# A change to a kernel

A Trainium2 kernel in raw Bass. Each change is traced through the code before it is run; then its result is given, and at the end why.

## The inputs

From the reference program:

~~~python
kernel_name = 'mk_sandwich_d1_jaxref_r8_5f4898'
~~~

The reference program's inputs, by name, type and shape:

~~~text
L0_attn_hidden_states: float32 [8, 256, 256]
L0_attn_in_proj_w: float32 [10304, 256]
L0_attn_conv_w: float32 [6144, 4]
L0_attn_conv_b: float32 [6144]
L0_attn_dt_bias: float32 [64]
L0_attn_A_log: float32 [64]
L0_attn_D: float32 [64]
L0_attn_norm_w: float32 [4096]
L0_attn_out_proj_w: float32 [256, 4096]
L0_ffn_gate_w: float32 [8, 256]
L0_ffn_expert_fc1: float32 [8, 176, 256]
L0_ffn_expert_fc2: float32 [8, 176, 256]
L0_ffn_expert_proj: float32 [8, 256, 176]
L0_ffn_shared_fc1: float32 [704, 256]
L0_ffn_shared_fc2: float32 [704, 256]
L0_ffn_shared_proj: float32 [256, 704]
L0_ffn_shared_gate_w: float32 [1, 256]
~~~

## The kernel

This version passes the check below. Parts that the changes do not touch are left out, as marked.

~~~python
import concourse.bass as bass
from concourse import mybir
from contextlib import ExitStack
def mamba_moe_sandwich_kernel(nc, x_d, wx_d, wz_d, wo_d, par_d, wdt_d, dtb_d, alog_d,
                              wf_d, wg_d, sq_const_d, mask_d, tie_d, l_const_d, r_const_d, f_hot_d, out_d):
    fp32, f32r, bf16 = mybir.dt.float32, mybir.dt.float32r, mybir.dt.bfloat16
    ALU = mybir.AluOpType
    ACT = mybir.ActivationFunctionType
    AX = mybir.AxisListType
    NBATCH, SEQ, HID = 8, 256, 256
    TOK = NBATCH * SEQ
    TILES = TOK // 128
    KH = HID // 128
    GROUPS, HPG, P = 8, 8, 64
    HEADS = GROUPS * HPG
    CT = HPG * P // 128
    CONVT = CT + 2
    TAPS = 4
    PAIRS = NBATCH // 2
    UT = 2 * SEQ
# ... lines 21 to 26 left out
    FT = 17
    CROWS = PARTS * ROUTES
    CHUNKS = TOK // UT
# ... lines 30 to 37 left out
    with outer:
        def sem(name):
            return outer.enter_context(nc.semaphore(name))
        def need(eng, s, value):
            if isinstance(value, int) and value <= 0:
                return
            eng.wait_ge(s, value)
        cs_parts = nc.dram_tensor("cs_parts", (GROUPS, LROWS, NBATCH * BLK * 128), bf16, kind="Internal").ap()
# ... lines 46 to 53 left out
        ssq = sb("ssq", [128, TOK], fp32)
# ... lines 55 to 57 left out
        dt_sb = sb("dt_sb", [128, TILES, GROUPS, HPG], fp32)
# ... lines 59 to 115 left out
        with nc.Block() as block:
            @block.sync
            def _(sp):
# ... lines 119 to 128 left out
                for i in range(PARTS):
                    for g in range(GROUPS):
                        sp.dma_start(cs_parts[g, HPG * i:HPG * i + HPG, :],
                                     csp[i][HPG * g:HPG * g + HPG, :]).then_inc(s_scr, 16)
                sp.wait_ge(s_scr, 16 * PARTS * GROUPS)
            @block.gpsimd
            def _(pool):
                pool.memset(epsc[:, :], EPS).then_inc(s_ms, 1)
                pool.memset(ssq[:, :], 0.0).then_inc(s_ms, 1)
# ... lines 138 to 146 left out
            def _(dve):
# ... lines 148 to 156 left out
                for i in range(4):
# ... lines 158 to 161 left out
                    for t in range(a, b):
                        ins = dve.tensor_scalar(xn[:, t, :], x_v[:, t, :], mv[:, t, 0:1], rstd[:, t:t + 1],
                                                ALU.subtract, ALU.mult)
                    ins.then_inc(s_xn, 1)
                dve.wait_ge(s_wdt, 1)
                dve.tensor_tensor(wdt_lo[:, :, :], wdt_raw[:, :, :], wdt_hi[:, :, :].bitcast(fp32),
                                  ALU.subtract).then_inc(s_wdt, 1)
                for n in range(4 * KH):
                    i, k = n // KH, n % KH
                    dve.wait_ge(s_hi0, n + 1)
                    dve.tensor_tensor(xnT_lo[:, k, 512 * i:512 * i + 512], PS[:, n, :],
                                      xnT_hi[:, k, 512 * i:512 * i + 512].bitcast(fp32),
                                      ALU.subtract).then_inc(s_lo0, 1)
                v, e, w, lnw, r, q = dtw
                dve.wait_ge(s_dtp, 1)
                dve.tensor_tensor(v[:, :].rearrange("p (t h) -> p t h", h=HEADS),
                                  PS[:, 0:2, :].rearrange("p b (t h) -> p (b t) h", h=HEADS),
                                  dtb[:, :].unsqueeze(1).to_broadcast([128, TILES, HEADS]), ALU.add).then_inc(s_v, 1)
                dve.wait_ge(s_a, 2)
                dve.tensor_scalar(w[:, :], e[:, :], 1.0, None, ALU.add).then_inc(s_v, 1)
                dve.wait_ge(s_v, 2)
                dve.scalar_tensor_tensor(r[:, :], w[:, :], -1.0, e[:, :], ALU.add, ALU.subtract).then_inc(s_v, 1)
                dve.reciprocal(q[:, :], w[:, :]).then_inc(s_v, 1)
                dve.wait_ge(s_v, 4)
                dve.tensor_tensor(q[:, :], r[:, :], q[:, :], ALU.mult).then_inc(s_v, 1)
                dve.wait_ge(s_a, 3)
                dve.wait_ge(s_v, 5)
                dve.tensor_tensor(lnw[:, :], lnw[:, :], q[:, :], ALU.subtract).then_inc(s_v, 1)
                dve.wait_ge(s_v, 6)
                dt_flat = dt_sb[:, :, :, :].rearrange("p t g h -> p (t g h)")
                dve.scalar_tensor_tensor(dt_flat, v[:, :], 0.0, lnw[:, :], ALU.max, ALU.add).then_inc(s_v, 1)
                dve.wait_ge(s_v, 7)
                dve.wait_ge(s_a, 4)
                dve.scalar_tensor_tensor(r[:, :].rearrange("p (t h) -> p t h", h=HEADS),
                                         dt_flat.rearrange("p (t h) -> p t h", h=HEADS), -1.0,
                                         expA[:, :].unsqueeze(1).to_broadcast([128, TILES, HEADS]),
                                         ALU.mult, ALU.mult).then_inc(s_v, 1)
                psum = PS[0:HEADS, :, 0:BLK * 128]
                for i in range(PARTS - 1):
                    src = psum if i == 0 else csr[0][:, :].rearrange("p (b n) -> p b n", b=NBATCH)
                    dve.wait_ge(s_p, i + 1)
                    dve.tensor_tensor(csr[i][:, :].rearrange("p (b n) -> p b n", b=NBATCH), src,
                                      csp[i][:, :].rearrange("p (b n) -> p b n", b=NBATCH),
                                      ALU.subtract).then_inc(s_r, 1)
# ... lines 206 to 267 left out
        xT = sb("xT", [128, 2, CT, UT], fp32)
        BC = sb("BC", [128, 2, 2, UT], fp32)
        acc = sb("acc", [128, 3, UT], fp32)
# ... lines 271 to 273 left out
        sz = sb("sz", [128, CT, UT], fp32)
        y = sb("y", [128, 2, 2, SEQ], fp32)
        y2 = sb("y2", [128, 2, 2, SEQ], fp32)
        gy = sb("gy", [128, 2, 2, SEQ], fp32)
        g_hi = sb("g_hi", [128, CT, UT], f32r)
        g_lo = sb("g_lo", [128, CT, UT], f32r)
        a_done, z_done, t_done, cb_done = sem("a_done"), sem("z_done"), sem("t_done"), sem("cb_done")
        d_done, yt_done, o_done = sem("decay_done"), sem("yT_done"), sem("proj_done")
        t0_done, xs_done, zs_done = sem("tap3_done"), sem("conv_silu_done"), sem("z_silu_done")
        exp_done = sem("exp_done")
        sq_done, hi_done = sem("y_squared"), sem("g_hi_done")
        wx_hi_done, wz_hi_done, wo_hi_done, wo_scaled = sem("wx_hi_done"), sem("wz_hi_done"), sem("wo_hi_done"), sem("wo_scaled")
        cbm_done, conv_done, tap_link, m_done = sem("cb_masked"), sem("conv_done"), sem("tap_link"), sem("m_done")
        y_done, xdt_done, oacc_done = sem("y_done"), sem("xdt_done"), sem("proj_added")
        pa_done, pd_done = sem("conv_params_ready"), sem("skip_params_ready")
        ssq_link, gy_done, lo_done = sem("squares_added"), sem("gated_done"), sem("g_lo_done")
# ... lines 290 to 296 left out
        def groups(eng, body):
            body(0, False)
            with eng.Fori(1, GROUPS - 1) as g:
                body(g, False)
            body(GROUPS - 1, True)
        with nc.Block() as block:
            @block.sync
            def _(sp):
                def load_lr(g, q, b, bt):
                    need(sp, d_done, BLK * (bt - 2) + BLK)
# ... lines 307 to 318 left out
                def body(g, last):
                    for q in range(PAIRS):
                        u = PAIRS * g + q
# ... lines 322 to 324 left out
                        for b in range(2):
                            if not (last and q == PAIRS - 1):
                                nq = (q + 1) % PAIRS
                                load_lr(g + 1 if q == PAIRS - 1 else g, nq, b, 2 * u + b + 2)
# ... lines 329 to 340 left out
            def _(pe):
                def in_proj(bank, whi, wlo, c0, q, s):
                    n = 0
                    for lhs, rhs in ((whi, xnT_hi), (whi, xnT_lo), (wlo, xnT_hi)):
                        for k in range(KH):
                            mm = pe.matmul(PS[:, bank, :], lhs[:, k, c0:c0 + 128], rhs[:, k, UT * q:UT * q + UT],
# ... lines 347 to 349 left out
                def conv_in(g, q, v, k, free):
                    need(pe, *free)
                    pe.wait_ge(wx_lo_done, CONVT * g + k + 1)
                    in_proj(XBANK[k], wx_hi, wx_lo, 128 * k, q, a_done)
                def z_in(g, q, u, ct, free):
                    need(pe, *free)
                    pe.wait_ge(wz_lo_done, CT * g + ct + 1)
                    in_proj(ZBANK[ct], wz_hi, wz_lo, 128 * ct, q, z_done)
                def c_by_b(u, up, b, bt):
                    pe.wait_ge(xs_done, CONVT * u + 2)
                    if b == 0:
                        need(pe, oacc_done, KH * (u - 1))
                    else:
                        pe.wait_ge(cbm_done, bt)
                    t = SEQ * b
                    pe.matmul(PO[:, 0:256], BC[:, up, 0, t:t + 128], BC[:, up, 1, t:t + 256],
                              start=True, stop=True)
                    pe.matmul(PO[:, 256:384], BC[:, up, 0, t + 128:t + 256], BC[:, up, 1, t + 128:t + 256],
                              start=True, stop=True).then_inc(cb_done, 1)
                def decay(u, b, bt, n):
                    if n == 0:
                        pe.wait_ge(l_in[b], 16 * (u + 1))
                        pe.wait_ge(r_in[b], 64 * (u + 1))
                    need(pe, exp_done, BLK * bt + n)
                    blk = BORDER[n]
                    for s in range(2):
                        mm = pe.matmul(PS[:, 2 + s, :], L[:, b, s, 128 * blk:128 * blk + 128],
                                       R[:, b, min(blk, 1), s, :, :], start=True, stop=True)
                    mm.then_inc(d_done, 1)
                def turn_x(u, up, b, bt, c):
                    if c == 0:
                        pe.wait_ge(xs_done, CONVT * u + CONVT)
                    need(pe, xdt_done, 2 * bt + c)
                    t = SEQ * b + 128 * c
                    for ct in range(CT):
                        mm = pe.transpose(PT[:, 128 * ct:128 * ct + 128], xT[:, up, ct, t:t + 128], ident[:, :])
                    mm.then_inc(t_done, 1)
                def y_t(par, bt, half):
                    if half == 0:
                        pe.wait_ge(m_done, BLK * bt + BLK)
                        pe.wait_ge(xdt_done, 2 * bt + 2)
                    need(pe, y_done, 2 * bt + half)
                    for cc in range(2):
                        ct = 2 * half + cc
                        for c in range(2):
                            for s in range(2):
                                h = 2 * ct + s
                                lhs = xdt[:, par, c, h, :]
                                o = PS[P * s:P * s + P, 5, SEQ * cc + 128 * c:SEQ * cc + SEQ]
                                rhs = M[:, par, 0:2, h, :] if c == 0 else M[:, par, 2, h, :]
                                mm = pe.matmul(o, lhs, rhs, start=(c == 0), stop=(c == 1))
                    mm.then_inc(yt_done, 1)
                def project(g, u, m):
                    if m == 0:
                        pe.wait_ge(lo_done, 4 * u + 4)
                        pe.wait_ge(wo_lo_done, CT * g + CT)
                        pe.wait_ge(cbm_done, min(2 * u + 4, 2 * PAIRS * GROUPS) if isinstance(u, int) else 2 * u + 4)
                    else:
                        pe.wait_ge(oacc_done, KH * u + m)
                    for ct in range(CT):
                        for n, (lhs, rhs) in enumerate(((wo_hi, g_hi), (wo_hi, g_lo), (wo_lo, g_hi))):
                            mm = pe.matmul(PO, lhs[:, ct, 128 * m:128 * m + 128], rhs[:, ct, :],
                                           start=(ct == 0 and n == 0), stop=(ct == CT - 1 and n == 2))
                    mm.then_inc(o_done, 1)
                def body(g, last):
                    for q in range(PAIRS):
                        u = PAIRS * g + q
                        first = isinstance(u, int) and u == 0
                        ahead = not (last and q == PAIRS - 1)
                        gv, qv, v = (g + 1 if q == PAIRS - 1 else g), (q + 1) % PAIRS, u + 1
                        gu = g if q else g - 1
                        up = q % 2
# ... lines 422 to 429 stand in the diff
                            y_t(1, bt - 1, 0)
                        decay(u, 0, bt, 1)
                        if ahead:
                            conv_in(gv, qv, v, 1, done(u, 5) if first else zdone(u - 1, 3))
                        decay(u, 0, bt, 2)
                        turn_x(u, up, 0, bt, 0)
                        z_in(g, q, u, 0, done(u, 3) if first else zdone(u - 1, 2))
                        if not first:
                            y_t(1, bt - 1, 1)
# ... lines 439 to 467 stand in the diff
                y_t(1, end - 1, 1)
                project(GROUPS - 1, PAIRS * GROUPS - 1, 0)
                project(GROUPS - 1, PAIRS * GROUPS - 1, 1)
            @block.scalar
            def _(act):
                def tap3(g, v, k):
                    n = CONVT * v + k
                    act.wait_ge(a_done, n + 1)
                    act.wait_ge(pa_done, g + 1)
                    need(act, xs_done, n - 2)
                    act.activation(acc[:, k % 3, :], PS[:, XBANK[k], :], ACT.Identity,
                                   scale=par_a[:, TAPS * k + TAPS - 1:TAPS * k + TAPS],
                                   bias=par_a[:, TAPS * CONVT + k:TAPS * CONVT + k + 1]).then_inc(t0_done, 1)
                def conv_silu(vp, v, k):
                    act.wait_ge(conv_done, CONVT * v + k + 1)
                    if k < 2:
                        need(act, cb_done, 2 * v - 2)
                        dst = BC[:, vp, k, :]
                    else:
                        need(act, y_done, 4 * v - 5 + (k - 2) // 2)
                        dst = xT[:, vp, k - 2, :]
                    act.activation(dst, acc[:, k % 3, :], ACT.Silu).then_inc(xs_done, 1)
                def z_silu(u, ct):
                    act.wait_ge(z_done, CT * u + ct + 1)
                    need(act, gy_done, 4 * u - 1 + ct // 2)
                    act.activation(sz[:, ct, :], PS[:, ZBANK[ct], :], ACT.Silu).then_inc(zs_done, 1)
                def decay_exp(par, bt, n):
                    act.wait_ge(d_done, BLK * bt + n + 1)
                    need(act, yt_done, 2 * bt - 2)
                    act.activation(M[:, par, BORDER[n], :, :].rearrange("p h (s i) -> p s h i", s=2),
                                   PD.rearrange("p s (h i) -> p s h i", i=64), ACT.Exp).then_inc(exp_done, 1)
                def square(bt, half):
                    n = 2 * bt + half
                    act.wait_ge(y_done, n + 1)
                    need(act, ssq_link, 2 * n - 2)
                    act.activation(y2[:, half, :, :], y[:, half, :, :], ACT.Square).then_inc(sq_done, 1)
                def gated_hi(u, b, bt, half):
                    n = 2 * bt + half
                    act.wait_ge(gy_done, n + 1)
                    need(act, o_done, KH * u)
                    act.activation(g_hi[:, 2 * half:2 * half + 2, SEQ * b:SEQ * b + SEQ], gy[:, half, :, :],
                                   ACT.Copy).then_inc(hi_done, 1)
                def split_x(g, k):
                    act.wait_ge(s_raw, 48 * g + 16)
                    need(act, a_done, CONVT * PAIRS * g - CONVT + k + 1)
                    act.activation(wx_hi[:, :, 128 * k:128 * k + 128], wraw_x[:, :, 128 * k:128 * k + 128],
                                   ACT.Copy).then_inc(wx_hi_done, 1)
                def split_z(g, ct):
                    act.wait_ge(s_raw, 48 * g + 32)
                    need(act, z_done, CT * PAIRS * g - CT + ct + 1)
                    act.activation(wz_hi[:, :, 128 * ct:128 * ct + 128], wraw_z[:, :, 128 * ct:128 * ct + 128],
                                   ACT.Copy).then_inc(wz_hi_done, 1)
                def split_o(g, ct):
                    act.wait_ge(wo_scaled, CT * g + ct + 1)
                    need(act, o_done, KH * PAIRS * g)
                    act.activation(wo_hi[:, ct, :], wraw_o[:, ct, :], ACT.Copy).then_inc(wo_hi_done, 1)
                for k in range(CONVT):
                    split_x(0, k)
                for k in range(CONVT):
                    tap3(0, 0, k)
                    if k >= 2:
                        conv_silu(0, 0, k - 2)
                conv_silu(0, 0, CONVT - 2)
                conv_silu(0, 0, CONVT - 1)
                for ct in range(CT):
                    split_z(0, ct)
                def body(g, last):
                    for q in range(PAIRS):
                        u = PAIRS * g + q
                        first = isinstance(u, int) and u == 0
                        ahead = not (last and q == PAIRS - 1)
                        gv, v, vp = (g + 1 if q == PAIRS - 1 else g), u + 1, (q + 1) % 2
                        bt = 2 * u
                        decay_exp(0, bt, 0)
                        if ahead:
# ... lines 543 to 559 stand in the diff
                        if q == 3 and not last:
                            for k in range(3, CONVT):
                                split_x(g + 1, k)
# ... lines 563 to 607 stand in the diff
                    dve.wait_ge(cb_done, bt + 1)
                    need(dve, m_done, BLK * bt)
                    dve.tensor_tensor(cbm[:, :], PO[:, 0:BLK * 128], mask[:, :], ALU.mult).then_inc(cbm_done, 1)
                def conv(g, v, k):
                    n = CONVT * v + k
                    dve.wait_ge(t0_done, n + 1)
                    dve.wait_ge(pa_done, g + 1)
                    src = PS[:, XBANK[k], :].rearrange("p (b t) -> p b t", b=2)
                    dst = acc[:, k % 3, :].rearrange("p (b t) -> p b t", b=2)
                    for i, s in enumerate(range(1, TAPS)):
                        if i:
                            dve.wait_ge(tap_link, 2 * n + i)
                        dve.scalar_tensor_tensor(dst[:, :, s:SEQ], src[:, :, 0:SEQ - s],
                                                 par_a[:, TAPS * k + TAPS - 1 - s:TAPS * k + TAPS - s],
                                                 dst[:, :, s:SEQ], ALU.mult, ALU.add)\
                           .then_inc(conv_done if s == TAPS - 1 else tap_link, 1)
                def decay_cb(par, bt, n):
                    if n == 0:
                        dve.wait_ge(cbm_done, bt + 1)
                    dve.wait_ge(exp_done, BLK * bt + n + 1)
                    blk = BORDER[n]
                    dve.scalar_tensor_tensor(M[:, par, blk, :, :], M[:, par, blk, :, :], 1.0,
                                             cbm[:, 128 * blk:128 * blk + 128].unsqueeze(1).to_broadcast([128, HPG, 128]),
                                             ALU.min, ALU.mult).then_inc(m_done, 1)
                def add_skip(g, up, b, bt, half):
                    n = 2 * bt + half
                    dve.wait_ge(yt_done, n + 1)
                    dve.wait_ge(pd_done, g + 1)
                    need(dve, sq_done, n - 1)
                    need(dve, gy_done, n - 1)
                    for cc in range(2):
                        ct = 2 * half + cc
                        ins = dve.scalar_tensor_tensor(y[:, half, cc, :], xT[:, up, ct, SEQ * b:SEQ * b + SEQ],
                                                       par_d_sb[:, ct:ct + 1], PY[:, cc, :], ALU.mult, ALU.add)
                    ins.then_inc(y_done, 1)
                def scale_x(g, q, par, b, bt, c):
                    dve.wait_ge(t_done, 2 * bt + c + 1)
                    need(dve, yt_done, 2 * bt - 2)
                    t = 4 * q + 2 * b + c
                    dve.tensor_tensor(xdt[:, par, c, :, :], PT.rearrange("p (h e) -> p h e", h=HPG),
                                      dt_sb[:, t, g, :].unsqueeze(2).to_broadcast([128, HPG, P]),
                                      ALU.mult).then_inc(xdt_done, 1)
                def add_proj(q, u, m):
                    dve.wait_ge(o_done, KH * u + m + 1)
                    o = outT[:, m, UT * q:UT * q + UT]
                    dve.tensor_tensor(o, PO, o, ALU.add).then_inc(oacc_done, 1)
                def conv_params(g):
                    dve.wait_ge(s_par, 16 * g + 16)
                    need(dve, t0_done, CONVT * PAIRS * g)
                    need(dve, conv_done, CONVT * PAIRS * g)
                    dve.tensor_copy(par_a[:, :], praw[:, 0:PA]).then_inc(pa_done, 1)
                def skip_params(g):
                    dve.wait_ge(s_par, 16 * g + 16)
                    need(dve, y_done, 4 * PAIRS * g)
                    dve.tensor_copy(par_d_sb[:, :], praw[:, PA:PA + CT]).then_inc(pd_done, 1)
                conv_params(0)
                for k in range(CONVT):
                    conv(0, 0, k)
                def body(g, last):
                    for q in range(PAIRS):
                        u = PAIRS * g + q
                        first = isinstance(u, int) and u == 0
                        ahead = not (last and q == PAIRS - 1)
                        gv, v = (g + 1 if q == PAIRS - 1 else g), u + 1
                        up = q % 2
                        gy_, upy = (g if q else g - 1), 1 - up
                        bt = 2 * u
# ... lines 675 to 680 stand in the diff
                        if not first:
                            add_skip(gy_, upy, 1, bt - 1, 0)
                        decay_cb(0, bt, 1)
                        if ahead:
                            conv(gv, v, 1)
                        scale_x(g, q, 0, 0, bt, 0)
                        decay_cb(0, bt, 2)
                        if not first:
                            add_skip(gy_, upy, 1, bt - 1, 1)
                        if ahead:
                            conv(gv, v, 2)
                        scale_x(g, q, 0, 0, bt, 1)
                        bt = 2 * u + 1
                        if q == 0:
                            skip_params(g)
                        mask_cb(bt)
                        decay_cb(1, bt, 0)
# ... lines 698 to 718 stand in the diff
                    add_proj(PAIRS - 1, PAIRS * GROUPS - 1, m)
            @block.gpsimd
            def _(pool):
                def gate(u, q, b, bt):
                    for half in range(2):
                        n = 2 * bt + half
                        cts = slice(2 * half, 2 * half + 2)
                        ts = slice(SEQ * b, SEQ * b + SEQ)
                        pool.wait_ge(y_done, n + 1)
                        pool.wait_ge(zs_done, CT * u + 2 * half + 2)
                        need(pool, hi_done, n - 1)
# ... lines 730 to 743 stand in the diff
                    pool.tensor_tensor(wx_lo[:, :, n], wraw_x[:, :, n], wx_hi[:, :, n].bitcast(fp32),
                                       ALU.subtract).then_inc(wx_lo_done, 1)
                def split_z(g, ct):
                    pool.wait_ge(wz_hi_done, CT * g + ct + 1)
                    n = slice(128 * ct, 128 * ct + 128)
                    pool.tensor_tensor(wz_lo[:, :, n], wraw_z[:, :, n], wz_hi[:, :, n].bitcast(fp32),
                                       ALU.subtract).then_inc(wz_lo_done, 1)
                def scale_o(g):
                    pool.wait_ge(s_raw, 48 * g + 48)
                    pool.wait_ge(s_par, 16 * g + 16)
                    for ct in range(CT):
                        pool.tensor_tensor(wraw_o[:, ct, :], wraw_o[:, ct, :],
                                           praw[:, PA + CT + ct:PA + CT + ct + 1].to_broadcast([128, HID]),
                                           ALU.mult).then_inc(wo_scaled, 1)
                def split_o(g):
                    for ct in range(CT):
                        pool.wait_ge(wo_hi_done, CT * g + ct + 1)
                        pool.tensor_tensor(wo_lo[:, ct, :], wraw_o[:, ct, :], wo_hi[:, ct, :].bitcast(fp32),
                                           ALU.subtract).then_inc(wo_lo_done, 1)
                for k in range(CONVT):
                    split_x(0, k)
                for ct in range(CT):
                    split_z(0, ct)
                def body(g, last):
                    for q in range(PAIRS):
                        u = PAIRS * g + q
                        first = isinstance(u, int) and u == 0
                        if q == 0 and not first:
                            for ct in range(CT):
                                split_z(g, ct)
                        if not first:
                            gate(u - 1, (q - 1) % PAIRS, 1, 2 * u - 1)
                        if q == 1:
                            split_o(g)
                        if q == 3 and not last:
                            for k in range(3, CONVT):
                                split_x(g + 1, k)
                        if q == 2 and not last:
                            for k in range(3):
                                split_x(g + 1, k)
                        gate(u, q, 0, 2 * u)
                        if q == 0:
                            scale_o(g)
                groups(pool, body)
                gate(PAIRS * GROUPS - 1, PAIRS - 1, 1, 2 * PAIRS * GROUPS - 1)
        mamba.close()
        sb = make_sb(outer)
        x1 = sb("x1", [128, TILES, HID], fp32)
        wf_raw = sb("wf_raw", [128, 2, 768], fp32)
        combT = sb("combT", [CROWS, TOK], bf16)
        f_hot = sb("f_hot", [CROWS, FT * 128], bf16)
        st = sb("st_b", [128, TILES, 6], fp32)
        mv = sb("mv_b", [128, TILES, 2], fp32)
        std = sb("std_b", [128, TILES], fp32)
        rstd = sb("rstd_b", [128, TILES], fp32)
        scl = sb("scl", [128, TILES], fp32)
        shf = sb("shf", [128, TILES], fp32)
        s2 = ExitStack()
        sb = make_sb(s2)
        xo = sb("xo", [128, TILES, HID], fp32)
        ones = sb("ones", [128, 1], fp32)
        rn = sb("rn", [128, TILES], fp32)
        v2 = sb("v2", [128, TILES], fp32)
        wg_raw = sb("wg_raw", [128, KH, ROUTES + 1], fp32)
        wg_hi = sb("wg_hi", [128, KH, ROUTES + 1], f32r)
        wg_lo = sb("wg_lo", [128, KH, ROUTES + 1], f32r)
        tie = sb("tie", [128, E * E], fp32)
# ... lines 811 to 834 left out
        with nc.Block() as block:
# ... lines 836 to 848 left out
            def _(pe):
                pe.wait_ge(s_on, 1)
                for t in range(TILES):
                    mm = pe.matmul(PS[:, 7, t:t + 1], ssq[:, 128 * t:128 * t + 128], ones[:, :], start=True, stop=True)
# ... lines 853 to 911 left out
            def _(dve):
# ... lines 913 to 923 left out
                dve.tensor_tensor(v2[:, :], rn[:, :], rn[:, :], ALU.mult).then_inc(s_xn2, 1)
                dve.wait_ge(s_xn2, 1)
                dve.tensor_tensor(v2[:, :], v2[:, :], mv[:, :, 1], ALU.mult).then_inc(s_d, 1)
# ... lines 927 to 929 left out
                dve.tensor_tensor(scl[:, :], rstd[:, :], rn[:, :], ALU.mult).then_inc(s_d, 1)
                dve.wait_ge(s_d, 5)
                dve.scalar_tensor_tensor(shf[:, :], mv[:, :, 0], -1.0, scl[:, :], ALU.mult, ALU.mult).then_inc(s_d, 1)
                dve.wait_ge(s_in, 16 * 4)
                for i in range(4):
                    a, b = QT * i, QT * i + QT
                    dve.wait_ge(s_xo, b)
                    dve.tensor_tensor(x1[:, a:b, :], x1[:, a:b, :], xo[:, a:b, :], ALU.add).then_inc(s_x1, 1)
# ... lines 938 to 945 left out
                for i in range(4):
# ... lines 947 to 950 left out
                    for t in range(a, b):
                        ins = dve.tensor_scalar(xo[:, t, :], x1[:, t, :], mv[:, t, 0:1], rstd[:, t:t + 1],
                                                ALU.subtract, ALU.mult)
                    ins.then_inc(s_n, 1)
                dve.wait_ge(s_g, 1)
                dve.tensor_tensor(wg_lo[:, :, :], wg_raw[:, :, :], wg_hi[:, :, :].bitcast(fp32),
                                  ALU.subtract).then_inc(s_g, 1)
                dve.tensor_copy(f_hot[:, :], hot_raw[:, :])
                for n in range(4 * KH):
                    i, k = n // KH, n % KH
                    dve.wait_ge(s_h2, n + 1)
                    dve.tensor_tensor(xnT_lo[:, k, 512 * i:512 * i + 512], PS[:, n, :],
                                      xnT_hi[:, k, 512 * i:512 * i + 512].bitcast(fp32),
                                      ALU.subtract).then_inc(s_l2, 1)
# ... lines 965 to 969 left out
                dve.tensor_tensor(pr[:, :, :], lg[:, :, 0:E], mx[:, :].unsqueeze(2).to_broadcast([128, TILES, E]),
                                  ALU.subtract).then_inc(s_q, 1)
                dve.wait_ge(s_e, 1)
                dve.tensor_reduce(mx[:, :], pr[:, :, :], AX.X, ALU.add).then_inc(s_q, 1)
                dve.wait_ge(s_e, 2)
                dve.tensor_scalar(sm[:, :], sm[:, :], 1.0, None, ALU.add).then_inc(s_q, 1)
# ... lines 976 to 979 left out
                dve.tensor_tensor(pr[:, :, :], pr[:, :, :], mx[:, :].unsqueeze(2).to_broadcast([128, TILES, E]),
                                  ALU.mult).then_inc(s_q, 1)
# ... lines 982 to 989 left out
                dve.tensor_tensor(eqs[:, :, :, :], eqs[:, :, :, :], before, ALU.mult).then_inc(s_q, 1)
                dve.wait_ge(s_q, 11)
                dve.tensor_tensor(gts[:, :, :, :], gts[:, :, :, :], eqs[:, :, :, :], ALU.add).then_inc(s_q, 1)
                dve.wait_ge(s_q, 12)
                dve.tensor_reduce(rank[:, :, :], gts[:, :, :, :], AX.X, ALU.add).then_inc(s_q, 1)
                dve.wait_ge(s_q, 13)
                dve.scalar_tensor_tensor(comb[:, :, 0:E], rank[:, :, :], 2.0, pr[:, :, :], ALU.is_lt,
                                         ALU.mult).then_inc(s_q, 1)
                dve.wait_ge(s_q, 14)
                src = comb
                for i in range(PARTS):
                    dve.tensor_copy(cparts[:, :, i, :], src[:, :, :]).then_inc(s_cp, 1)
                    if i < PARTS - 1:
                        dve.wait_ge(s_cp, i + 1)
                        dve.tensor_tensor(comb_r[:, :, :], src[:, :, :], cparts[:, :, i, :], ALU.subtract).then_inc(s_q, 1)
# ... lines 1005 to 1013 left out
        sl = sb("sl", [128, 2, UT], fp32)
        hm = sb("hm", [128, 2, UT], fp32)
        hc = sb("hc", [128, 2, UT], fp32)
        h_hi = sb("h_hi", [128, CHUNKS, UT], f32r)
        h_lo = sb("h_lo", [128, CHUNKS, UT], f32r)
# ... lines 1019 to 1029 left out
        with nc.Block() as block:
# ... lines 1031 to 1039 left out
            def _(pe):
                def hidden(f, par, c, which, bank, s):
                    n = 0
                    for whl, xhl in ((wf_hi, xnT_hi), (wf_hi, xnT_lo), (wf_lo, xnT_hi)):
                        for k in range(KH):
                            w0 = 256 * k + 128 * which
                            mm = pe.matmul(PS[:, bank, :], whl[:, par, w0:w0 + 128], xhl[:, k, UT * c:UT * c + UT],
# ... lines 1047 to 1050 left out
                def project(j, par, c):
                    pe.wait_ge(hlo_done, j + 1)
                    need(pe, fa_done, j)
# ... lines 1054 to 1059 left out
                def body(f, pair, par, last):
                    pe.wait_ge(wfl_done, f + 1)
                    for c in range(CHUNKS):
                        j = CHUNKS * f + c
                        need(pe, hc_done, j - 1)
# ... lines 1065 to 1070 left out
                        pe.matmul(PS[:, 4 + c % 2, :], hot, combT[:, UT * c:UT * c + UT],
# ... lines 1072 to 1075 left out
                end = CHUNKS * FT
                project(end - 2, 0, CHUNKS - 2)
                project(end - 1, 0, CHUNKS - 1)
            @block.scalar
            def _(act):
                def split(f, pair, par):
                    act.wait_ge(s_f[par], 16 * (pair + 1))
                    need(act, p_done, CHUNKS * (f - 1))
                    act.activation(wf_hi[:, par, :], wf_raw[:, par, :], ACT.Copy).then_inc(wfh_done, 1)
                split(0, 0, 0)
                def high(j, c):
                    act.wait_ge(hc_done, j + 1)
                    need(act, p_done, j - 3)
                    act.activation(h_hi[:, c, :], hc[:, c % 2, :], ACT.Copy).then_inc(hhi_done, 1)
                def body(f, pair, par, last):
                    for c in range(CHUNKS):
                        j = CHUNKS * f + c
                        act.wait_ge(f1_done, j + 1)
                        need(act, hm_done, j - 1)
# ... lines 1095 to 1100 left out
            def _(dve):
                def add_up(j, c):
                    dve.wait_ge(p_done, j + 1)
                    o = outT[:, :, UT * c:UT * c + UT]
                    dve.tensor_tensor(o, PS[:, 6:8, :], o, ALU.add).then_inc(fa_done, 1)
                def body(f, pair, par, last):
                    for c in range(CHUNKS):
# ... lines 1108 to 1110 left out
                        dve.tensor_tensor(hm[:, c % 2, :], PS[:, 2 + c % 2, :], sl[:, c % 2, :], ALU.mult).then_inc(hm_done, 1)
                        dve.wait_ge(hm_done, j + 1)
                        need(dve, hlo_done, j - 1)
                        dve.tensor_tensor(hc[:, c % 2, :], PS[:, 4 + c % 2, :], hm[:, c % 2, :], ALU.mult).then_inc(hc_done, 1)
# ... lines 1115 to 1117 left out
                end = CHUNKS * FT
                add_up(end - 2, CHUNKS - 2)
                add_up(end - 1, CHUNKS - 1)
            @block.gpsimd
            def _(pool):
                def split(f, pair, par):
                    pool.wait_ge(wfh_done, f + 1)
                    pool.tensor_tensor(wf_lo[:, par, :], wf_raw[:, par, :], wf_hi[:, par, :].bitcast(fp32),
                                       ALU.subtract).then_inc(wfl_done, 1)
                split(0, 0, 0)
                def body(f, pair, par, last):
                    for c in range(CHUNKS):
                        j = CHUNKS * f + c
                        pool.wait_ge(hhi_done, j + 1)
                        pool.tensor_tensor(h_lo[:, c, :], hc[:, c % 2, :], h_hi[:, c, :].bitcast(fp32),
                                           ALU.subtract).then_inc(hlo_done, 1)
# ... lines 1134 to 1142 left out
        with nc.Block() as block:
# ... lines 1144 to 1152 left out
            def _(dve):
                for i in range(4):
# ... lines 1155 to 1166 left out
                    dve.scalar_tensor_tensor(shf[:, a:b], mv[:, a:b, 0], -1.0, rstd[:, a:b], ALU.mult,
                                             ALU.mult).then_inc(s_d4, 1)
                    dve.wait_ge(s_sc4, b)
                    dve.tensor_tensor(res[:, a:b, :], res[:, a:b, :], x1[:, a:b, :], ALU.add).then_inc(s_o4, 1)
# ... lines 1171 to 1187 left out
def kernel(L0_attn_hidden_states, L0_attn_in_proj_w, L0_attn_conv_w, L0_attn_conv_b, L0_attn_dt_bias,
# ... lines 1189 to 1195 left out
    G, CT, HID, INTER, GN, H = 8, 4, 256, 4096, 1024, 64
    E, F, FS, FT = 8, 176, 704, 17
# ... lines 1198 to 1227 left out
    after = one(np.arange(128)[None, None, :] > 64 * np.arange(2)[None, :, None] + np.arange(64)[:, None, None])
    after = np.stack([after, 0 * after, after], axis=2)
# ... lines 1230 to 1249 left out
~~~

## The check

Each version is built for the chip and then run in the instruction-level simulator with its race detector on. The run must end, and the outputs must be finite and agree with the reference within bounds. A version can fail by a data race, a semaphore race, a deadlock, NaN or inf, wrong values, a read of memory that it has not written, or a refusal by the build. The simulator fills memory that was never written with NaN and refuses most reads of bytes that still belong to an earlier tile.

## Change 1, to the kernel above

~~~diff
--- before.py
+++ after.py
@@ -422,8 +422,6 @@
                         bt = 2 * u
                         done = lambda w, k: (conv_done, CONVT * w + k + 1)
                         zdone = lambda w, ct: (zs_done, CT * w + ct + 1)
-                        c_by_b(u, up, 0, bt)
-                        decay(u, 0, bt, 0)
                         if ahead:
                             conv_in(gv, qv, v, 0, done(u, 4))
                         if not first:
@@ -439,29 +437,34 @@
                         if ahead:
                             conv_in(gv, qv, v, 2, done(v, 0))
                         turn_x(u, up, 0, bt, 1)
+                        c_by_b(u, up, 1, bt + 1)
+                        decay(u, 1, bt + 1, 0)
                         z_in(g, q, u, 1, done(v, 1) if ahead else zdone(u - 1, 3))
                         bt = 2 * u + 1
-                        c_by_b(u, up, 1, bt)
-                        decay(u, 1, bt, 0)
                         if ahead:
                             conv_in(gv, qv, v, 3, zdone(u, 0))
                             conv_in(gv, qv, v, 4, done(v, 2))
                         decay(u, 1, bt, 1)
+                        y_t(0, bt - 1, 0)
                         if not first:
                             project(gu, u - 1, 0)
                         decay(u, 1, bt, 2)
-                        y_t(0, bt - 1, 0)
+                        if ahead:
+                            conv_in(gv, qv, v, 5, zdone(u, 1))
                         if not first:
                             project(gu, u - 1, 1)
-                        if ahead:
-                            conv_in(gv, qv, v, 5, zdone(u, 1))
                         turn_x(u, up, 1, bt, 0)
                         y_t(0, bt - 1, 1)
                         z_in(g, q, u, 2, done(v, 3) if ahead else zdone(u, 0))
                         turn_x(u, up, 1, bt, 1)
+                        if ahead:
+                            c_by_b(v, 1 - up, 0, 2 * v)
+                            decay(v, 0, 2 * v, 0)
                         z_in(g, q, u, 3, done(v, 5) if ahead else zdone(u, 1))
                 for k in range(CONVT):
                     conv_in(0, 0, 0, k, (conv_done, (0, 0, 1, 0, 3, 2)[k]))
+                c_by_b(0, 0, 0, 0)
+                decay(0, 0, 0, 0)
                 groups(pe, body)
                 end = 2 * PAIRS * GROUPS
                 y_t(1, end - 1, 0)
@@ -543,17 +546,17 @@
                             tap3(gv, v, 0)
                         if not first:
                             gated_hi(u - 1, 0, bt - 2, 1)
+                            square(bt - 2, 1)
                         if q == 0 and not first:
                             for ct in range(CT):
                                 split_z(g, ct)
                         decay_exp(0, bt, 1)
                         if ahead:
                             tap3(gv, v, 1)
-                        if not first:
+                        decay_exp(0, bt, 2)
+                        if not first:
+                            gated_hi(u - 1, 1, bt - 1, 0)
                             square(bt - 1, 0)
-                        decay_exp(0, bt, 2)
-                        if not first:
-                            gated_hi(u - 1, 1, bt - 1, 0)
                         if q == 1:
                             for ct in range(CT):
                                 split_o(g, ct)
@@ -563,45 +566,43 @@
                         z_silu(u, 0)
                         if ahead:
                             conv_silu(vp, v, 0)
-                        if not first:
-                            square(bt - 1, 1)
-                        if ahead:
+                            tap3(gv, v, 2)
                             conv_silu(vp, v, 1)
-                            tap3(gv, v, 2)
-                        if not first:
-                            gated_hi(u - 1, 1, bt - 1, 1)
                         z_silu(u, 1)
                         bt = 2 * u + 1
                         decay_exp(1, bt, 0)
+                        if not first:
+                            gated_hi(u - 1, 1, bt - 2, 1)
                         if ahead:
                             tap3(gv, v, 3)
                         decay_exp(1, bt, 1)
                         if ahead:
                             tap3(gv, v, 4)
+                        if not first:
+                            square(bt - 2, 1)
                         decay_exp(1, bt, 2)
                         if q == 2 and not last:
                             for k in range(3):
                                 split_x(g + 1, k)
                         if ahead:
                             conv_silu(vp, v, 2)
-                        square(bt - 1, 0)
-                        if ahead:
                             tap3(gv, v, 5)
                             conv_silu(vp, v, 3)
+                        square(bt - 1, 0)
+                        if ahead:
+                            conv_silu(vp, v, 4)
                         gated_hi(u, 0, bt - 1, 0)
-                        if ahead:
-                            conv_silu(vp, v, 4)
                         z_silu(u, 2)
-                        square(bt - 1, 1)
                         if ahead:
                             conv_silu(vp, v, 5)
                         z_silu(u, 3)
                 groups(act, body)
                 end = 2 * PAIRS * GROUPS
                 gated_hi(PAIRS * GROUPS - 1, 0, end - 2, 1)
+                square(end - 2, 1)
                 for half in range(2):
+                    gated_hi(PAIRS * GROUPS - 1, 1, end - 1, half)
                     square(end - 1, half)
-                    gated_hi(PAIRS * GROUPS - 1, 1, end - 1, half)
             @block.vector
             def _(dve):
                 def mask_cb(bt):
@@ -675,6 +676,8 @@
                         if q == PAIRS - 1 and ahead:
                             conv_params(g + 1)
                         mask_cb(bt)
+                        if not first:
+                            scale_x(gy_, (q - 1) % PAIRS, 1, 1, bt - 1, 1)
                         decay_cb(0, bt, 0)
                         if ahead:
                             conv(gv, v, 0)
@@ -698,21 +701,21 @@
                         if ahead:
                             conv(gv, v, 3)
                         decay_cb(1, bt, 1)
+                        if ahead:
+                            conv(gv, v, 4)
+                        add_skip(g, up, 0, bt - 1, 0)
                         if not first:
                             add_proj((q - 1) % PAIRS, u - 1, 0)
-                        if ahead:
-                            conv(gv, v, 4)
                         decay_cb(1, bt, 2)
-                        add_skip(g, up, 0, bt - 1, 0)
+                        if ahead:
+                            conv(gv, v, 5)
                         if not first:
                             add_proj((q - 1) % PAIRS, u - 1, 1)
-                        if ahead:
-                            conv(gv, v, 5)
                         scale_x(g, q, 1, 1, bt, 0)
                         add_skip(g, up, 0, bt - 1, 1)
-                        scale_x(g, q, 1, 1, bt, 1)
                 groups(dve, body)
                 end = 2 * PAIRS * GROUPS
+                scale_x(GROUPS - 1, PAIRS - 1, 1, 1, end - 1, 1)
                 add_skip(GROUPS - 1, 1, 1, end - 1, 0)
                 add_skip(GROUPS - 1, 1, 1, end - 1, 1)
                 for m in range(KH):
@@ -730,14 +733,14 @@
                         need(pool, lo_done, n - 1)
                         pool.tensor_tensor(gy[:, half, :, :], y[:, half, :, :], sz[:, cts, ts],
                                            ALU.mult).then_inc(gy_done, 1)
+                        pool.wait_ge(hi_done, n + 1)
+                        pool.tensor_tensor(g_lo[:, cts, ts], gy[:, half, :, :], g_hi[:, cts, ts].bitcast(fp32),
+                                           ALU.subtract).then_inc(lo_done, 1)
                         pool.wait_ge(sq_done, n + 1)
                         tok = ssq[:, UT * q + SEQ * b:UT * q + SEQ * b + SEQ]
                         for cc in range(2):
                             need(pool, ssq_link, 2 * n + cc)
                             pool.tensor_tensor(tok, tok, y2[:, half, cc, :], ALU.add).then_inc(ssq_link, 1)
-                        pool.wait_ge(hi_done, n + 1)
-                        pool.tensor_tensor(g_lo[:, cts, ts], gy[:, half, :, :], g_hi[:, cts, ts].bitcast(fp32),
-                                           ALU.subtract).then_inc(lo_done, 1)
                 def split_x(g, k):
                     pool.wait_ge(wx_hi_done, CONVT * g + k + 1)
                     n = slice(128 * k, 128 * k + 128)
~~~

### Trace

1. The hunks, in order.
- PE body top: `c_by_b(u, up, 0, bt)` and `decay(u, 0, bt, 0)` leave (PO, banks 2 and 3; cb_done, d_done).
- PE body rest: `c_by_b(u, up, 1, bt + 1)` and its first decay move ahead of `z_in(…1…)`; `y_t(0, bt - 1, 0)` goes before `project(…0)`; `conv_in` 5 before `project(…1)`; block v's first c_by_b and decay are issued before `z_in` 3, and block 0's before the loop.
- ACT body and tail: squares and gated_hi reordered (sq_done, hi_done), and tap3 2 put before conv_silu 1 (t0_done, xs_done).
- DVE top: `scale_x(…, 1, 1, bt - 1, 1)` enters from the previous body.
- DVE rest: conv 4, conv 5, add_skip and add_proj permuted; the last scale_x moves to a tail.
- Pool gate: g_lo is written before the ssq adds.

2. PO overwrite by the early `c_by_b(v, 1 - up, 0, 2 * v)`. Its wait is `need(pe, oacc_done, KH * (u - 1))` with v, so KH*u = 2u. For u = 5 that is 10: add_proj of block 4, both halves, has read PO. The other PO reader is mask_cb(11), and project(4, 0) earlier on PE waited `cbm_done` 2*4+4 = 12, which covers it. For u = 0 the oacc wait is 0 and no project runs, so does anything hold PO until mask_cb(1) has read it? `turn_x(0, up, 1, 1, 1)` just before waits xdt_done 3, that is scale_x(1, c=0). On DVE that follows decay_cb(1, 1, 0), which executes `dve.wait_ge(cbm_done, bt + 1)` = 2. So mask_cb(1) is complete before the increment that PE saw. Closed.

3. BC for the early c_by_b: `pe.wait_ge(xs_done, CONVT * u + 2)` for v asks for conv_silu(v, 0) and (v, 1), both in ACT's body u, the earlier half. The parity 1 - up matches vp = (q+1)%2, also across groups because PAIRS is 4. The overwrite of BC waits cb_done 2v-2, which still counts block v-2's second product. Sound.

4. Banks 2 and 3 with L, R: `need(pe, exp_done, BLK * bt + n)` for bt = 2v, n = 0 requires all three exponentials of 2u+1; decay_exp(1, bt, 2) stands earlier in ACT's body u. L and R for v, b=0 are loaded by load_lr in sp body u, waiting d_done BLK*2u+BLK, met by decay(u, 0, 2). Lines 329 to 340 of sp are left out; the printed loads need nothing that comes later. The order of d_done increments stays bt 0: n 0,1,2; bt 1: 0,1,2. The pre-loop call asks exp_done 0 and l_in 16, so it starts the count correctly.

5. The X and Z banks. Initial waits (0,0,1,0,3,2) and the free lambdas show chains k0,k2,k4 / k1,z1,k5,z3 / z0,k3,z2. The PE order remains conv0, conv1, z0, conv2, z1, conv3, conv4, conv5, z2, z3, and each free argument names its predecessor. The moved conv 5 keeps zdone(u, 1), and z_silu(u, 1) precedes decay_exp(1, bt, 0) on ACT. No bank is taken early.

6. The delayed scale_x(2u-1, c=1). Args: gy_, (q-1)%PAIRS, par 1, b 1, giving t = 4q'+3, right for the previous pair; at q = 0 the group is g-1. PT holds turn_x(2u-1, 1), and the next PT writer, turn_x(2u, 0), needs xdt_done 2*2u = 4u, which counts this scale_x. xdt's old reader: yt_done 2(2u-1)-2 = 4u-4 means y_t(2u-3) is finished. y_t(1, 2u-1, 0) waits xdt_done 4u. Does DVE reach it? In front are only mask_cb(2u), waiting cb_done 2u+1, supplied at the end of PE's body u-1, and at q == 3 `conv_params(g + 1)`, whose t0_done and conv_done counts come from earlier bodies. For the last block the tail call supplies xdt_done 128 before y_t(63, 0). No loop of waits.

7. ACT against pool, with n = 2bt+half. ACT's gated_hi sequence per body is n = 4u-3, 4u-2, 4u-1, 4u; squares follow the same sequence. Pool waits per n: gy (y_done n+1), then hi_done n+1, then sq_done n+1. ACT's gated_hi waits gy_done n+1, whose pool predecessor wants sq_done n. For n = 4u-3, square 4u-4 was issued in body u-1. For 4u-2, square(bt-2, 1) is now directly after gated_hi at the body top. For 4u-1, square(bt-1, 0) stands before. For 4u, square(2u-1, 1) stands before decay_exp(1, bt, 2). Each is earlier on ACT, so there is no cycle.

8. Square's own wait, ssq_link 2n-2: adds of n-2 finished. With n = 4u-1 that is pool's n = 4u-3 adds, needing sq_done 4u-2 only, already issued. y2[half] is thus free. The gate reorder leaves gy alive: `need(pool, hi_done, n - 1)` and lo_done n-1 protect it. The new g_lo waits hi_done n+1, and gated_hi waited o_done KH*u, so project(u-1) has read g_lo.

9. add_skip: y[half] needs sq_done n-1 and gy_done n-1. For add_skip(2u-1, 1), n = 4u-1, sq_done 4u-2 is square(2u-2, 1), the second ACT item after tap3(v, 0); it depends on gy n = 4u-3, from pool's body u-1. For add_skip(2u, 0), n = 4u, sq_done 4u-1 is square(2u-1, 0), done in the first half. Closed.

10. Can PE's project(u-1, 0) stall everything? It needs lo_done 4u, so gated_hi(2u-1, 1), behind z_silu(u, 1) and decay_exp(1, bt, 0), whose matmuls PE issued before this project. At q = 1 it also needs split_o on pool, after gate(2u-1, half 1) has met sq_done 4u; that square sits behind decay_exp(1, bt, 1) and tap3(v, 4). PE issued decay 1 and conv 4 before project. y_t(0, 2u, 0), now ahead, wants y_done 4u, add_skip(2u-1, 1), in DVE's first half. Then project 1 wants oacc_done 2(u-1)+1: add_proj 0 follows add_skip(2u, 0), whose y_t is already issued. So this holds too.

11. End of PE's body: y_t(0, 2u, 1) needs y_done 4u+1 from add_skip(2u, 0), before add_proj 0. turn_x(1, c=1) needs scale_x(1, 0), after add_proj 1, whose project is earlier. z3 needs conv 5, fed by tap3 5 after conv_silu 2. At q = 0 split_z on ACT follows square(4u-3), whose waits are y_done and pool's older ssq_link; wz_lo then releases z0. At q = 2 and 3, split_x needs a_done counts already reached. The tails, n = 125, 126, 127, alternate gated_hi and square as pool waits.

12. Weighing: no deadlock cycle, unguarded overwrite or changed count was found. The riskiest new access is the early PO write of c_by_b(1, …, 0, 2) with a zero oacc wait, closed by `need(pe, xdt_done, 2 * bt + c)` in turn_x together with decay_cb's cbm_done wait. The forecast is a pass, with slight doubt from the left-out sp lines.

Verdict before the run: it passes the check (chance of passing: 88 in 100).

### Result

The version deadlocked.

~~~text
DeadlockException: Deadlock detected!
simulate(): machine quiescent with 17 timeline(s) still parked — deadlock:
  Core 0: PL waits for ACT, ACT waits for PE, PE waits for PL.
  The program has branches, so an instruction said to be still to come may never run.
  Core 0: PL is stuck at I-7202 (EventSemaphore, just before kernel.py:743): y_squared (Sem134) is 11 and must be >= 12. ACT I-3964 (Activation, kernel.py:506) would add 1, but comes 7 instructions after I-3953, where ACT is stuck; 36 more instructions would add to it.
  Core 0: ACT is stuck at I-3953 (EventSemaphore, just before kernel.py:481): a_done (Sem123) is 27 and must be >= 28. PE I-1516 (Matmult, kernel.py:346) would add 1, but comes 5 instructions after I-1511, where PE is stuck; 44 more instructions would add to it.
  Core 0: PE is stuck at I-1511 (Matmult, kernel.py:346): wx_lo_done (Sem152) is 9 and must be >= 10. P
~~~

## Trying a fix

At u = 3, pool in `gate(2, 2, 1, 5)`, half 1, n = 11, wants y_squared 12. ACT's `square(5, 1)` supplies it, but change 1 put it after `tap3(gv, v, 3)` and `tap3(gv, v, 4)`. ACT wants a_done 6*4+3+1 = 28, the matmul of `conv_in(1, 0, 4, 3, ...)`. PE wants wx_lo_done 6+3+1 = 10. The message is cut there; by the code, pool's `split_x(1, 3)` adds it, and at q == 3 that stands after the gate. Three waits close a circle. A repair can issue this square before tap 3. Directly behind `gated_hi(u - 1, 1, bt - 2, 1)` keeps the changed pairing of high part and square. The splits for k 0 to 2 at q == 2 precede the next body's taps and need no mending.

~~~diff
--- before.py
+++ after.py
@@ -574,4 +574,5 @@
                         if not first:
                             gated_hi(u - 1, 1, bt - 2, 1)
+                            square(bt - 2, 1)
                         if ahead:
                             tap3(gv, v, 3)
@@ -579,6 +580,4 @@
                         if ahead:
                             tap3(gv, v, 4)
-                        if not first:
-                            square(bt - 2, 1)
                         decay_exp(1, bt, 2)
                         if q == 2 and not last:
~~~

Pool can finish n = 4u-1 and split the new group's columns before ACT asks for tap 3. The moved square adds no blocking wait: `gated_hi` has just seen gy_done 4u, which pool reaches after y_done 4u and after the adds of n = 4u-2, beyond the ssq_link count wanted. The order and number of sq_done increments stay. A second fault at a later group boundary, likely in left-out sp loads if anywhere, is the remaining risk; a pass is expected. Chance of passing: 88 in 100.

The patched version passed the check.

The run confirms that issuing the square before tap 3 breaks the circle; it bears out the ordering argument but does not test the two hunks apart, and the patched version was not run on a chip. This cures the fault. It gives up only the change's placement of this square behind taps 3 and 4 and `decay_exp(1, bt, 1)`. The forecast's mention of `sp` loads is a guess at left-out lines; no such fault showed.

## Why change 1 failed

A wait can be met only if its producer does not stand, through any stream, behind the waiter itself. This follows from the code's waits and each engine's issue order. Before the change `square(bt - 1, 1)` stood ahead of `tap3(gv, v, 3)`, so Pool could reach its split. A chip would hang too: the Trainium skill's hang page names unsatisfiable semaphore waits as a cause.

The trace in hindsight. Step 11 fell short: "At q = 2 and 3, split_x needs a_done counts already reached" examines only ACT's `split_x`. Pool's function of the same name, which raises `wx_lo_done`, and its place behind both halves of the gate were never visited.

Step 10 had both other pieces: the square "sits behind decay_exp(1, bt, 1) and tap3(v, 4)" and "PE issued decay 1 and conv 4 before project". It took for granted that conv 3 and conv 4 could issue, though `conv_in` contains `pe.wait_ge(wx_lo_done, CONVT * g + k + 1)`. Its close, "So this holds too", is therefore false at q == 3 of every group but the last. Step 7's "there is no cycle" followed only the y, gy, g_hi and square counters, without what lies between ACT's items. Step 12's finding of no cycle falls with these.

To carry over. When a producer is moved later on one engine's stream, list every wait it now stands behind and follow each through the other streams, including the rare trips (here q == 3) where a consumer's stream carries extra work for the next group.
